# Interleave the later first-layer node tiles with the cross-partition sort steps, and loosen the ordering of the edge-block copies

A Trainium2 kernel in raw Bass, reviewed for correctness before it was run.

## The reference

~~~python
import numpy as np
import jax
import jax.numpy as jnp
def _softmax(x, axis=-1):
    return jax.nn.softmax(x, axis=axis)
def _gelu(x):
    return jax.nn.gelu(x, approximate=True)
def _silu(x):
    return jax.nn.silu(x)
def _sigmoid(x):
    return jax.nn.sigmoid(x)
def _layernorm(x, axis=-1, eps=1e-05):
    m = jnp.mean(x, axis=axis, keepdims=True)
    v = jnp.var(x, axis=axis, keepdims=True)
    return (x - m) / jnp.sqrt(v + eps)
def _scatter_add(tgt, idx, src, axis=0):
    return tgt.at[idx].add(src)
def _segment_sum(src, seg, n):
    return jax.ops.segment_sum(src, seg, n)
kernel_name = 'mk_gnn_ffn_d1_gnn_r8_647cb0'
def setup_inputs(seed: int=0):
    np.random.seed(seed)
    _w = jnp.asarray
    def _rec_inputs():
        import jax
        import jax.numpy as jnp
        _gk = jax.random.key(seed)
        x = -0.0003713 + 1 * jax.random.normal(jax.random.fold_in(_gk, 1), (6250, 256), jnp.float32)
        src = jax.random.randint(jax.random.fold_in(_gk, 2), (100000,), 0, 6250, jnp.int32)
        dst = jnp.minimum((6250 * jax.random.uniform(jax.random.fold_in(_gk, 3), (100000,)) ** 2.0).astype(jnp.int32), 49999)
        _o = jnp.argsort(dst, stable=True)
        src = src[_o]
        dst = dst[_o]
        return (x, src, dst)
    x, src, dst = _rec_inputs()
    def _L0_gnn_setup():
        import jax, jax.numpy as jnp
        import numpy as np
        N_NODES = 6250
        N_EDGES = 100000
        D_IN = 256
        D_HID = 256
        D_OUT = 256
        key = jax.random.key(seed)
        k_x, k_e, k_w1, k_wm = jax.random.split(key, 4)
        input_matrix = jax.random.normal(k_x, (N_NODES, D_IN), dtype=jnp.float32)
        adjacency_coo_matrix = jax.random.randint(k_e, (2, N_EDGES), 0, N_NODES, dtype=jnp.int32)
        fc_w = jax.random.normal(k_w1, (D_IN, D_HID), dtype=jnp.float32) * (1.0 / np.sqrt(D_IN))
        fc_b = jnp.zeros((D_HID,), dtype=jnp.float32)
        lim = np.sqrt(6.0 / (D_IN + D_HID + D_OUT)).astype(np.float32)
        weights_matrix = jax.random.uniform(k_wm, (D_IN + D_HID, D_OUT), dtype=jnp.float32, minval=-lim, maxval=lim)
        return {'input_matrix': input_matrix, 'adjacency_coo_matrix': adjacency_coo_matrix, 'fc_w': fc_w, 'fc_b': fc_b, 'weights_matrix': weights_matrix}
    _L0_gnn_all = _L0_gnn_setup()
    _L0_gnn_in = {k: v for k, v in _L0_gnn_all.items() if k in ('fc_w', 'fc_b', 'weights_matrix')}
    del _L0_gnn_all
    def _L0_ffn_setup():
        import jax, jax.numpy as jnp
        import numpy as np
        TOP_K = 2
        LN_EPS = 1e-05
        key = jax.random.key(seed)
        ks = jax.random.split(key, 8)
        B, S, D, E, H = (16, 1024, 256, 8, 1024)
        x = jax.random.normal(ks[0], (B, S, D), dtype=jnp.float32)
        Wr = jax.random.normal(ks[1], (D, E), dtype=jnp.float32) * 0.1
        br = jnp.zeros((E,), dtype=jnp.float32)
        ln_g = jnp.ones((E, D), dtype=jnp.float32)
        ln_b = jnp.zeros((E, D), dtype=jnp.float32)
        W1 = jax.random.normal(ks[2], (E, D, H), dtype=jnp.float32) * (1.0 / np.sqrt(D))
        b1 = jnp.zeros((E, H), dtype=jnp.float32)
        W2 = jax.random.normal(ks[3], (E, H, D), dtype=jnp.float32) * (1.0 / np.sqrt(H))
        b2 = jnp.zeros((E, D), dtype=jnp.float32)
        return {'x': x, 'Wr': Wr, 'br': br, 'ln_g': ln_g, 'ln_b': ln_b, 'W1': W1, 'b1': b1, 'W2': W2, 'b2': b2}
    _L0_ffn_all = _L0_ffn_setup()
    _L0_ffn_in = {k: v for k, v in _L0_ffn_all.items() if k in ('Wr', 'br', 'ln_g', 'ln_b', 'W1', 'b1', 'W2', 'b2')}
    del _L0_ffn_all
    return {'x': x, 'src': src, 'dst': dst, 'L0_gnn_fc_w': _L0_gnn_in['fc_w'], 'L0_gnn_fc_b': _L0_gnn_in['fc_b'], 'L0_gnn_weights_matrix': _L0_gnn_in['weights_matrix'], 'L0_ffn_Wr': _L0_ffn_in['Wr'], 'L0_ffn_br': _L0_ffn_in['br'], 'L0_ffn_ln_g': _L0_ffn_in['ln_g'], 'L0_ffn_ln_b': _L0_ffn_in['ln_b'], 'L0_ffn_W1': _L0_ffn_in['W1'], 'L0_ffn_b1': _L0_ffn_in['b1'], 'L0_ffn_W2': _L0_ffn_in['W2'], 'L0_ffn_b2': _L0_ffn_in['b2']}
def reference(x, src, dst, L0_gnn_fc_w, L0_gnn_fc_b, L0_gnn_weights_matrix, L0_ffn_Wr, L0_ffn_br, L0_ffn_ln_g, L0_ffn_ln_b, L0_ffn_W1, L0_ffn_b1, L0_ffn_W2, L0_ffn_b2):
    import jax
    import jax.numpy as jnp
    def _L0_gnn_ref(input_matrix, adjacency_coo_matrix, fc_w, fc_b, weights_matrix):
        import jax, jax.numpy as jnp
        import numpy as np
        N_NODES = 6250
        N_EDGES = 100000
        D_IN = 256
        D_HID = 256
        D_OUT = 256
        n_nodes = input_matrix.shape[0]
        edge_src = adjacency_coo_matrix[0]
        edge_trg = adjacency_coo_matrix[1]
        neighbors = input_matrix[edge_trg]
        neighbors_repr = jax.nn.relu(neighbors @ fc_w + fc_b)
        aggregated = jax.ops.segment_max(neighbors_repr, edge_src, num_segments=n_nodes)
        aggregated = jnp.maximum(aggregated, 0.0)
        concat = jnp.concatenate([input_matrix, aggregated], axis=1)
        return concat @ weights_matrix
    def _L0_ffn_ref(x, Wr, br, ln_g, ln_b, W1, b1, W2, b2):
        import jax, jax.numpy as jnp
        import numpy as np
        TOP_K = 2
        LN_EPS = 1e-05
        B, S, D = x.shape
        N = B * S
        xt = x.reshape(N, D)
        logits = xt @ Wr + br
        probs = jax.nn.softmax(logits, axis=-1)
        top_p, top_idx = jax.lax.top_k(probs, TOP_K)
        weights = top_p / top_p.sum(axis=-1, keepdims=True)
        mu = xt.mean(axis=-1, keepdims=True)
        var = ((xt - mu) ** 2).mean(axis=-1, keepdims=True)
        xn = (xt - mu) * jax.lax.rsqrt(var + LN_EPS)
        xe = xn[None, :, :] * ln_g[:, None, :] + ln_b[:, None, :]
        h = jax.nn.gelu(jnp.einsum('end,edh->enh', xe, W1) + b1[:, None, :], approximate=False)
        y = jnp.einsum('enh,ehd->end', h, W2) + b2[:, None, :]
        y_tok = jnp.transpose(y, (1, 0, 2))
        sel = jnp.take_along_axis(y_tok, top_idx[:, :, None], axis=1)
        out = (weights[:, :, None] * sel).sum(axis=1)
        return out.reshape(B, S, D)
    edge_index = jnp.stack([src, dst])
    x = x + _L0_gnn_ref(_layernorm(x, axis=-1), edge_index, L0_gnn_fc_w, L0_gnn_fc_b, L0_gnn_weights_matrix)
    x = x + _L0_ffn_ref(_layernorm(x, axis=-1)[None], L0_ffn_Wr, L0_ffn_br, L0_ffn_ln_g, L0_ffn_ln_b, L0_ffn_W1, L0_ffn_b1, L0_ffn_W2, L0_ffn_b2)[0]
    return x
_drawn_inputs = setup_inputs
def setup_inputs(seed=0):
    import zlib
    import numpy as np
    out = dict(_drawn_inputs(seed))
    spreads = {'L0_gnn_fc_b': (0.0, 0.1),
     'L0_ffn_br': (0.0, 0.1),
     'L0_ffn_ln_g': (1.0, 0.2),
     'L0_ffn_ln_b': (0.0, 0.312),
     'L0_ffn_b1': (0.0, 0.306),
     'L0_ffn_b2': (0.0, 0.1)}
    factors = {}
    for name, (base, spread) in spreads.items():
        noise = np.random.default_rng([zlib.crc32(name.encode()), seed]).standard_normal(out[name].shape)
        drawn = base * np.exp(spread * noise) if base else spread * noise
        out[name] = jnp.asarray(drawn.astype(out[name].dtype))
    for name, factor in factors.items():
        out[name] = (out[name] * factor).astype(out[name].dtype)
    return out
~~~

## The kernel before

This version passed the check below.

Parts that the change does not touch are left out, as marked.

~~~python
from contextlib import ExitStack
import concourse.bass as bass
from concourse import mybir
F32 = mybir.dt.float32
F16 = mybir.dt.float16
BF16 = mybir.dt.bfloat16
I32 = mybir.dt.int32
ALU = mybir.AluOpType
ACT = mybir.ActivationFunctionType
AX = mybir.AxisListType
P = 128
N_NODES = 6250
N_EDGES = 100000
D = 256
DC = D // P
E = 8
H = 1024
HC = H // P
EPS = 1e-5
NT = -(-N_NODES // P)
G = 7
NG = NT // G
TAIL = N_NODES - (NT - 1) * P
SORT_F = 1024
SRC_P, SRC_F = 125, 800
DST_BITS = 13
LEVELS = 17
FREE_LEVELS = 10
W = -(-N_EDGES // P)
HALF = 17
GTURNS = W // (2 * HALF)
ZERO_ROW = W * P
FT = 256
SUB = FT // P
REGION = 6528
FTILES = (2 * N_NODES + E * (FT - 1)) // FT
SLOT_ROWS = E * REGION + FT + 2 * P
TRASH = E * REGION + FT
ROW = D + 2
ACC_PAD = NT * P
ACC_ROWS = ACC_PAD + P
WS = 64.0
XB = 4
PK_W = 2 * (DC * H + HC * D) // 2
PK_G = PK_W
PK_B = PK_G + DC
PK_B1 = PK_B + DC
PK_B2 = PK_B1 + HC
PACK = PK_B2 + D
PARAMS = PACK - PK_W
assert NG * G == NT and GTURNS * 2 * HALF == W and SRC_P * SRC_F == N_EDGES
assert FTILES % XB == 0
C_IDENT = 0
C_TRI = C_IDENT + P
C_ONES = C_TRI + P
C_IOTA = C_ONES + P
C_SIGN = C_IOTA + P
C_EXP = C_SIGN + LEVELS - FREE_LEVELS + 1
C_EBASE = C_EXP + G * E
C_VALID = C_EBASE + G * E
C_TRASH = C_VALID + NT
C_TRASH2 = C_TRASH + NT
C_TOKEN = C_TRASH2 + NT
C_TILE = C_TOKEN + NT
C_PADID = C_TILE + FTILES
C_ALL = C_PADID + 1
EDGE_STEPS = 13
TAB_STEPS = 21
CR_DIAG = 3
CR_DONE = 10
FTAB_STEPS = 28
RANK_AT = 14
EXP_AT = 15
ROUTE_STEPS = 39
SORT_TURN_AT = []
_n = 4 + FREE_LEVELS * (FREE_LEVELS + 1)
for _m in range(1, LEVELS - FREE_LEVELS + 1):
    SORT_TURN_AT += [_n + 1, _n + 1 + 2 * _m]
    _n = SORT_TURN_AT[-1] + 2 * FREE_LEVELS
SORT_DONE = _n
_flips = FREE_LEVELS * (FREE_LEVELS + 1) // 2
SORT_TURN_FROM = []
for _m in range(1, LEVELS - FREE_LEVELS + 1):
    SORT_TURN_FROM += [(_flips + 1) % 2, (_flips + 1 + 1 + _m) % 2]
    _flips += 1 + 1 + _m + 1 + FREE_LEVELS
SORT_ENDS_IN = _flips % 2
def constants():
    import numpy as np
    c = np.zeros((P, C_ALL), np.float32)
    p = np.arange(P)
    c[:, C_IDENT:C_IDENT + P] = np.eye(P)
    c[:, C_TRI:C_TRI + P] = p[:, None] < p[None, :]
    c[:, C_ONES:C_ONES + P] = 1
    c[:, C_IOTA:C_IOTA + P] = p[None, :]
    sign = [1 - 2 * ((p >> (lv - FREE_LEVELS)) & 1) for lv in range(FREE_LEVELS, LEVELS + 1)]
    c[:, C_SIGN] = sign[0]
    for j in range(1, len(sign)):
        c[:, C_SIGN + j] = sign[j - 1] * sign[j]
    c[:, C_EXP:C_EXP + G * E] = np.tile(np.arange(E), G)
    c[:, C_EBASE:C_EBASE + G * E] = np.tile(np.arange(E) * REGION, G)
    node = np.arange(NT)[None, :] * P + p[:, None]
    c[:, C_VALID:C_VALID + NT] = node < N_NODES
    c[:, C_TRASH:C_TRASH + NT] = (node >= N_NODES) * (TRASH + p[:, None])
    c[:, C_TRASH2:C_TRASH2 + NT] = (node >= N_NODES) * (TRASH + P + p[:, None])
    c[:, C_TOKEN:C_TOKEN + NT] = node
    c[:, C_TILE:C_TILE + FTILES] = np.arange(FTILES)
    c[:, C_PADID] = ACC_PAD + p
    return c
def gnn_moe_kernel(nc, x, src, dst, fc, fc_b, w_bot, wr, br, params, w1, w2, const, out, scratch_kind="Internal"):
    ctx = ExitStack()
    with ctx:
        def sb(name, shape, dt=F32):
            return ctx.enter_context(nc.sbuf_tensor(name, shape, dt))
        def sem(name):
            return ctx.enter_context(nc.semaphore(name))
        def dram(name, shape, dt=F32):
            return nc.dram_tensor(name, shape, dt, kind=scratch_kind).ap()
        h_dram = dram("h_rows", [NT * P, D])
        key_dram = dram("sorted_keys", [P * SORT_F])
        hist = dram("history", [ZERO_ROW + 1, D])
        slots = dram("slots", [SLOT_ROWS, ROW])
        acc = dram("acc", [ACC_ROWS, D])
        packs = dram("packs", [E, P, PACK])
        bank = [ctx.enter_context(nc.psum_tensor(f"bank{i}", [P, 512], F32)) for i in range(8)]
        cst = sb("cst", [P, C_ALL])
        ident = cst[:, C_IDENT:C_IDENT + P]
        tri = cst[:, C_TRI:C_TRI + P]
        ones = cst[:, C_ONES:C_ONES + P]
        iota = cst[:, C_IOTA:C_IOTA + P]
        X = sb("X", [P, NT, D])
        fc_sb = sb("fc_sb", [P, DC, 2 * D])
        fcb_sb = sb("fcb_sb", [1, 2 * D])
        wb_sb = sb("wb_sb", [P, DC, D])
        wr_sb = sb("wr_sb", [P, DC, E])
        br_sb = sb("br_sb", [P, E])
        rs0 = sb("rs0", [P, NT])
        nb0 = sb("nb0", [P, NT])
        eps = sb("eps", [P, 1])
        keyA = sb("keyA", [P, SORT_F])
# ... lines 140 to 155 left out
        POOL_WORDS = 22400
        pool = sb("pool", [P, POOL_WORDS])
        class Area:
            def __init__(self):
                self.at = 0
            def take(self, *shape, dt=F32):
# ... lines 162 to 168 left out
                if dt != F32:
                    a = a.bitcast(dt)
                if len(shape) > 1:
                    names = "abc"[:len(shape)]
                    a = a.rearrange(f"p ({' '.join(names)}) -> p {' '.join(names)}",
                                    **{k: s for k, s in zip(names, shape)})
                return a
        a0 = Area()
        xn0 = a0.take(G, D)
        xT0 = a0.take(G, DC, P)
        h0 = a0.take(G, D)
        st0 = a0.take(G, 6)
# ... lines 181 to 343 left out
        def pick(pe, at, t):
            pe.wait_ge(s_ohs, 1 + at + (t + 1))
            pe.wait_ge(s_agg, 1 + at + max(t - 1, 0))
            pe.matmul(bank[2 + t % 2][:, 0:D], ohs[:, t, :], carry[:, :], start=True, stop=True).then_inc(s_cm2, 1)
        def graph(pe, at, t):
            pe.wait_ge(s_aTc, 1 + at + (t + 1))
            pe.wait_ge(s_x2, 1 + at + max(t - 1, 0))
            for c in range(DC):
                mm = pe.matmul(bank[6 + t % 2][:, 0:D], aggT[:, t, c * P:(c + 1) * P], wb_sb[:, c, :],
                               start=c == 0, stop=c == DC - 1)
            mm.then_inc(s_my, 1)
        def logits(pe, k, at, t):
            pe.wait_ge(s_xiTc, 1 + at + (t + 1))
            if t == 0:
                pe.wait_ge(s_agg, 1 + at + G)
            for c in range(DC):
                mm = pe.matmul(bank[2][:, t * E:(t + 1) * E], xinT[:, t, c * P:(c + 1) * P], wr_sb[:, c, :],
                               start=c == 0, stop=c == DC - 1)
            mm.then_inc(s_lg, 1)
        def stats(v, a, s_in, st, s_bn, at, t):
            v.wait_ge(s_in, 1 + at + (t + 1))
# ... lines 365 to 434 left out
        def _(sp):
# ... lines 436 to 442 left out
            sp.dma_start(X[0:TAIL, NT - 1, :], x[full:N_NODES, :]).then_inc(s_xt, 16)
            sp.dma_start(fc_sb[:, :, :], fc.rearrange("(k p) n -> p k n", p=P)).then_inc(s_w, 16)
            sp.dma_start(fcb_sb[:, :], fc_b).then_inc(s_w, 16)
            sp.dma_start(wb_sb[:, :, :], w_bot.rearrange("(k p) n -> p k n", p=P)).then_inc(s_w, 16)
            sp.dma_start(wr_sb[:, :, :], wr.rearrange("(k p) n -> p k n", p=P)).then_inc(s_w, 16)
            sp.dma_start(br_sb[:, :], br).then_inc(s_w, 16)
            with sp.Fori(0, NG) as k:
                sp.wait_ge(s_h0, G * k + G)
                sp.dma_start(h_tiles[:, bass.ds(k * G, G), :], h0).then_inc(s_hst, 16)
            sp.wait_ge(s_sort, SORT_DONE)
            sp.dma_start(key_dram.rearrange("(p f) -> p f", p=P), keys[SORT_ENDS_IN][:, :]).then_inc(s_kout, 16)
# ... lines 454 to 459 left out
            def store_history(k, half):
                sp.wait_ge(s_state, 1 + 2 * HALF * k + HALF * (half + 1))
                sp.dma_start(hist_cols[:, bass.ds(2 * HALF * k + HALF * half, HALF), :],
                             state[half]).then_inc(s_hist[half], 16)
            def load_weights(k, part):
# ... lines 465 to 467 left out
                sp.dma_start(a, w[bass.ds(k, 1)].rearrange("e p k h -> p (e k) h")).then_inc(s_wl, 16)
            sp.wait_ge(s_hst, 16 * NG)
            def prepare(k, first=False):
                load_weights(k, 0)
                if not first:
# ... lines 473 to 508 left out
            for b in range(2, XB):
                load_slots(b, b)
            with sp.Fori(0, FTILES // XB - 1) as t:
                for b in range(XB):
                    sp.wait_ge(s_yt, 1 + SUB * (t * XB + b) + SUB)
# ... lines 514 to 521 left out
            sp.wait_ge(s_out, 16)
            sp.wait_ge(s_hst, 16 * NG)
            sp.wait_ge(s_wst, 16 * E)
            sp.wait_ge(s_acc0, 16 * (NG + 1))
        @block.gpsimd
        def _(pool_e):
# ... lines 528 to 530 left out
            acc_bound = pool_e.to_reg(ACC_ROWS - 1)
            pool_e.wait_ge(s_hst, 16 * NG)
            def gather_half(k, half, first=False):
                pool_e.wait_ge(s_blk, 2 * k + (half + 1))
                pool_e.sem_inc(s_pool_on, 1)
                for u in range(HALF):
                    if not first:
                        pool_e.wait_ge(s_state, 1 + 2 * HALF * k + (HALF * (half - 1) + u + 1))
                        pool_e.sem_inc(s_pool_on, 1)
                    pool_e.indirect_dma_start(
                        ring[:, u, :], None, h_dram, bass.IndirectOffsetOnAxis(iblk[half][:, u:u + 1], 0),
                        bounds_check=h_bound, oob_is_err=True).then_inc(s_g[u], 16)
            gather_half(0, 0, first=True)
            gather_half(0, 1)
            with pool_e.Fori(1, GTURNS) as k:
                gather_half(k, 0)
                gather_half(k, 1)
            def gather_ends(k):
# ... lines 549 to 551 left out
                for t in range(G):
                    pool_e.indirect_dma_start(
                        end[:, t, :], None, hist, bass.IndirectOffsetOnAxis(nidx[:, t:t + 1], 0),
                        bounds_check=hist_bound, oob_is_err=True).then_inc(s_end[t], 16)
            def scatter_rows(k):
                pool_e.wait_ge(s_route, 1 + (k + 1) * ROUTE_STEPS)
                for t in range(G):
                    pool_e.wait_ge(s_row, (k * G + (t + 1)) * 2)
                    pool_e.sem_inc(s_pool_on, 1)
                    for r in range(2):
                        pool_e.indirect_dma_start(
                            slots, bass.IndirectOffsetOnAxis(pos_i[:, r, t:t + 1], 0), rows[r][:, t, :], None,
                            bounds_check=slot_bound, oob_is_err=True).then_inc(s_scat, 16)
            pool_e.wait_ge(s_hist[0], 16 * GTURNS)
            pool_e.wait_ge(s_hist[1], 16 * GTURNS)
            pool_e.wait_ge(s_zst, 16)
            gather_ends(0)
            with pool_e.Fori(0, NG - 1) as k:
                gather_ends(k + 1)
                scatter_rows(k)
            scatter_rows(NG - 1)
            pool_e.wait_ge(s_acc0, 16 * (NG + 1))
            def add_rows(t, first=False):
                for b in range(XB):
                    for s in range(SUB):
                        pool_e.wait_ge(s_yw, SUB * (t * XB + b) + (s + 1))
                        if not (first and b == 0 and s == 0):
                            pool_e.wait_ge(s_add, 16 * (SUB * (t * XB + b) + s))
                        pool_e.sem_inc(s_pool_on, 1)
                        pool_e.indirect_dma_start(
                            acc, bass.IndirectOffsetOnAxis(xs[b][:, s, D:D + 1].bitcast(I32), 0), yw[:, s, :], None,
                            bounds_check=acc_bound, oob_is_err=True, compute_op=ALU.add).then_inc(s_add, 16)
            add_rows(0, first=True)
            with pool_e.Fori(1, FTILES // XB) as t:
                add_rows(t)
        @block.scalar
        def _(act):
            for s in from_one["act"]:
                act.sem_inc(s, 1)
            def group0(k, first=False):
                act.wait_ge(s_nb0, NG)
                for t in range(G):
                    n = k * G + t
                    act.activation(xn0[:, t, :], X[:, bass.ds(n, 1), :].rearrange("p n d -> p (n d)"), ACT.Identity,
                                   bias=nb0[:, bass.ds(n, 1)], scale=rs0[:, bass.ds(n, 1)]).then_inc(s_xn0, 1)
                if not first:
                    act.wait_ge(s_hst, 16 * k)
                for t in range(G):
                    act.wait_ge(s_t0, k * G + (t + 1))
                    act.copy(xT0[:, t, :, :].rearrange("p k q -> p (k q)"), bank[t % 2][:, 0:D]).then_inc(s_xT0, 1)
                    if t >= 1:
                        hidden(k, t - 1)
                hidden(k, G - 1)
            def hidden(k, t):
                n = k * G + t
                act.wait_ge(s_m0, k * G + (t + 1))
                act.activation(h0[:, t, :], bank[2 + t % 3][:, 0:D], ACT.Relu).then_inc(s_h0, 1)
                act.activation(X[:, bass.ds(n, 1), :].rearrange("p n d -> p (n d)"), bank[2 + t % 3][:, D:2 * D],
                               ACT.Copy).then_inc(s_b0, 1)
            with act.Fori(0, NG) as k:
                act.wait_ge(s_mv0, k * G + G)
                act.wait_ge(s_eps, 1)
                act.activation(sd0, mv0[:, :, 1], ACT.Sqrt, bias=eps[:, 0:1]).then_inc(s_sd0, 1)
            group0(0, first=True)
            with act.Fori(1, NG) as k:
                group0(k)
            for m in range(2 * (LEVELS - FREE_LEVELS)):
                to = keys[1 - SORT_TURN_FROM[m]]
                for q in range(2):
                    act.wait_ge(s_st, 2 * m + q + 1)
                    act.copy(to[:, q * 512:(q + 1) * 512], bank[5 + q][:, :]).then_inc(s_sc, 1)
            def blocks(k, half):
                act.wait_ge(s_state, 1 + 2 * HALF * k)
                at = 2 * HALF * k + HALF * half
                act.copy(fblk[half], same[:, bass.ds(at, HALF)])
                act.copy(iblk[half], idx[:, bass.ds(at, HALF)]).then_inc(s_blk, 1)
            def high(k, part):
                w1h, w1l, w2h, w2l = halves(wpk)
                dst_ = w1h if part == 0 else w2h
                a = wld.rearrange("p (k h) -> p k h", k=DC if part == 0 else HC)
                act.wait_ge(s_wl, 48 * k + (32 if part == 0 else 48))
                act.activation(dst_, a, ACT.Copy, scale=WS).then_inc(s_hi, 1)
            act.wait_ge(s_edge_t, EDGE_STEPS)
            with act.Fori(0, E) as k:
                blocks(k, 0)
                blocks(k, 1)
                high(k, 0)
                high(k, 1)
            with act.Fori(E, GTURNS) as k:
                blocks(k, 0)
                blocks(k, 1)
            act.wait_ge(s_crm, 2)
            act.copy(carry[:, :], bank[7][:, 0:D]).then_inc(s_cr, 1)
            act.wait_ge(s_tab, TAB_STEPS)
            act.copy(nidx, hrow[:, 0:G]).then_inc(s_nblk, 1)
            def nodes(k, first=False, last=False):
                for t in range(G):
                    act.wait_ge(s_ohT, k * G + (t + 1))
                    act.copy(ohs[:, t, :], bank[t % 2][:, 0:P]).then_inc(s_ohs, 1)
                for t in range(G):
                    act.wait_ge(s_aT, k * G + (t + 1))
                    act.copy(aggT[:, t, :], bank[4 + t % 2][:, 0:D]).then_inc(s_aTc, 1)
                if not last:
                    act.wait_ge(s_agg, 1 + k * G + G)
                    act.copy(nidx, hrow[:, bass.ds(k * G + G, G)]).then_inc(s_nblk, 1)
                act.wait_ge(s_mv2, k * G + G)
                act.activation(sd2, mv2[:, :, 1], ACT.Sqrt, bias=eps[:, 0:1]).then_inc(s_sd2, 1)
                for t in range(G):
                    act.wait_ge(s_xiT, k * G + (t + 1))
                    act.copy(xinT[:, t, :], bank[t % 2][:, 0:D]).then_inc(s_xiTc, 1)
                act.wait_ge(s_mv3, k * G + G)
                act.activation(sd3, mv3[:, :, 1], ACT.Sqrt, bias=eps[:, 0:1]).then_inc(s_sd3, 1)
                act.wait_ge(s_nb3, k + 1)
                if not first:
                    act.wait_ge(s_scat, 16 * 2 * G * k)
                for t in range(G):
                    for r in range(2):
                        act.activation(rows[r][:, t, 0:D], xin[:, t, :], ACT.Identity, bias=nb3[:, t:t + 1],
                                       scale=rs3[:, t:t + 1]).then_inc(s_row, 1)
                act.wait_ge(s_route, 1 + k * ROUTE_STEPS + EXP_AT)
                act.activation(rv[4], rv[3], ACT.Exp).then_inc(s_exp, 1)
            nodes(0, first=True)
            with act.Fori(1, NG - 1) as k:
                nodes(k)
            nodes(NG - 1, last=True)
            def inputs(k, b, nxt=0):
                j = k * XB + b
                act.wait_ge(s_pk[b % 2], 16 * (k * (XB // 2)) + 16 * (b // 2 + 1))
                act.wait_ge(s_fT, j + 1)
                act.wait_ge(s_xl, 1 + j)
                for c in range(DC):
                    act.activation(xe[:, c, :], bank[0][:, c * FT:(c + 1) * FT], ACT.Identity,
                                   bias=pk[b % 2][:, PK_B + c:PK_B + c + 1],
                                   scale=pk[b % 2][:, PK_G + c:PK_G + c + 1]).then_inc(s_xe, 1)
            def gelus(k, b):
                j = k * XB + b
                for c in range(HC):
                    act.wait_ge(s_g1, HC * j + (2 * (c // 2) + 2))
                    act.activation(hf[:, c, :], bank[1 + c // 2][:, (c % 2) * FT:(c % 2 + 1) * FT], ACT.Gelu,
                                   bias=pk[b % 2][:, PK_B1 + c:PK_B1 + c + 1], scale=1.0 / WS).then_inc(s_gelu, 1)
            inputs(0, 0)
            with act.Fori(0, FTILES // XB - 1) as k:
                for b in range(XB):
                    gelus(k, b)
                    inputs(k + (b + 1) // XB, (b + 1) % XB)
            for b in range(XB):
                gelus(FTILES // XB - 1, b)
                if b + 1 < XB:
                    inputs(FTILES // XB - 1, b + 1)
        @block.tensor
        def _(pe):
            for s in from_one["pe"]:
                pe.sem_inc(s, 1)
            pe.wait_ge(s_w, 16 * 5)
            pe.wait_ge(s_cst, 16)
            with pe.Fori(0, NG) as k:
                def turn0(t):
                    pe.wait_ge(s_xn0, k * G + (t + 1))
                    pe.wait_ge(s_xT0, 1 + k * G + max(t - 1, 0))
                    for c in range(DC):
                        mm = pe.transpose(bank[t % 2][:, c * P:(c + 1) * P], xn0[:, t, c * P:(c + 1) * P], ident)
                    mm.then_inc(s_t0, 1)
                def product0(t):
                    pe.wait_ge(s_xT0, 1 + k * G + (t + 1))
                    pe.wait_ge(s_b0, 1 + k * G + max(t - 2, 0))
                    b = bank[2 + t % 3]
                    n = k * G + t
                    pe.matmul(b[:, :], ones[0:1, :], fcb_sb[:, :], start=True, stop=False)
                    for c in range(DC):
                        pe.matmul(b[:, :], xT0[:, t, c, :], fc_sb[:, c, :], start=False, stop=False)
                    pe.matmul(b[:, D:2 * D], ident, X[:, bass.ds(n, 1), :].rearrange("p n d -> p (n d)"),
                              start=False, stop=True).then_inc(s_m0, 1)
                turn0(0)
                for t in range(1, G):
                    turn0(t)
                    product0(t - 1)
                product0(G - 1)
            for m in range(2 * (LEVELS - FREE_LEVELS)):
                pe.wait_ge(s_sort, SORT_TURN_AT[m])
                fr = keys[SORT_TURN_FROM[m]]
                for q in range(2):
                    if m > 0:
                        pe.wait_ge(s_sc, 2 * m - 1 + q)
                    for c in range(4):
                        cc = 4 * q + c
                        mm = pe.transpose(bank[5 + q][:, c * P:(c + 1) * P], fr[:, cc * P:(cc + 1) * P], ident)
                    mm.then_inc(s_st, 1)
            def count(k, half, first=False, last=False):
                pe.wait_ge(s_ohh, 2 * k + (half + 1))
                for u in range(HALF):
                    mm = pe.matmul(bank[7][:, 0:NT], ohl[:, u, :], ohh[:, u, :],
                                   start=first and u == 0, stop=last and u == HALF - 1)
                mm.then_inc(s_cm, 1)
            count(0, 0, first=True)
            count(0, 1)
            with pe.Fori(1, GTURNS - 1) as k:
                count(k, 0)
                count(k, 1)
            count(GTURNS - 1, 0)
            count(GTURNS - 1, 1, last=True)
            pe.wait_ge(s_tab, 1)
            pe.matmul(bank[6][:, 0:NT], tri, cnt[:, :], start=True, stop=True)
            pe.matmul(bank[6][:, 64:64 + NT], ones, cnt[:, :], start=True, stop=True).then_inc(s_tabm, 1)
            pe.wait_ge(s_state, 1 + 2 * HALF * GTURNS)
            pe.wait_ge(s_cr, CR_DIAG)
            for c in range(DC):
                pe.transpose(bank[4][:, c * P:(c + 1) * P], state[1][:, HALF - 1, c * P:(c + 1) * P], ident)
            for c in range(2):
                mm = pe.matmul(bank[5][:, c * P:(c + 1) * P], ones, diag[:, c, :], start=True, stop=True)
            mm.then_inc(s_crm, 1)
            pe.wait_ge(s_cr, CR_DONE)
            for c in range(DC):
                mm = pe.transpose(bank[7][:, c * P:(c + 1) * P], cT[:, c, :], ident)
            mm.then_inc(s_crm, 1)
            pe.wait_ge(s_cr, CR_DONE + 1)
            pe.wait_ge(s_tab, TAB_STEPS)
            with pe.Fori(0, NG) as k:
                at = k * G
                pe.wait_ge(s_xiTc, 1 + at)
                pe.wait_ge(s_route, 1 + k * ROUTE_STEPS)
                for t in range(G):
                    pe.wait_ge(s_oht, at + (t + 1))
                    pe.wait_ge(s_ohs, 1 + at + max(t - 1, 0))
                    pe.transpose(bank[t % 2][:, 0:P], oht[:, t, :], ident).then_inc(s_ohT, 1)
                    if t >= 1:
                        pick(pe, at, t - 1)
                pick(pe, at, G - 1)
                for t in range(G):
                    pe.wait_ge(s_agg, 1 + at + (t + 1))
                    pe.wait_ge(s_aTc, 1 + at + max(t - 1, 0))
                    for c in range(DC):
                        mm = pe.transpose(bank[4 + t % 2][:, c * P:(c + 1) * P], agg[:, t, c * P:(c + 1) * P], ident)
                    mm.then_inc(s_aT, 1)
                    if t >= 1:
                        graph(pe, at, t - 1)
                graph(pe, at, G - 1)
                for t in range(G):
                    pe.wait_ge(s_xin, 1 + at + (t + 1))
                    if t < 2:
                        pe.wait_ge(s_ohs, 1 + at + G)
                    pe.wait_ge(s_xiTc, 1 + at + max(t - 1, 0))
                    for c in range(DC):
                        mm = pe.transpose(bank[t % 2][:, c * P:(c + 1) * P], xin[:, t, c * P:(c + 1) * P], ident)
                    mm.then_inc(s_xiT, 1)
                    if t >= 1:
                        logits(pe, k, at, t - 1)
                logits(pe, k, at, G - 1)
                pe.wait_ge(s_route, 1 + k * ROUTE_STEPS + RANK_AT)
                pe.matmul(bank[3][:, 0:G * E], tri, mk.rearrange("p g e -> p (g e)"), start=True, stop=True)
                pe.matmul(bank[3][:, 64:64 + G * E], ones, mk.rearrange("p g e -> p (g e)"),
                          start=True, stop=True).then_inc(s_rank, 1)
            def turn(k, b):
                j = k * XB + b
                pe.wait_ge(s_xs[b], 16 * k + 16)
                pe.wait_ge(s_xe, 1 + DC * j)
                for c in range(DC):
                    for s in range(SUB):
                        mm = pe.transpose(bank[0][:, c * FT + s * P:c * FT + (s + 1) * P],
                                          xs[b][:, s, c * P:(c + 1) * P], ident)
                mm.then_inc(s_fT, 1)
            def product1(k, b):
                j = k * XB + b
# ... lines 814 to 816 left out
                for h in range(HC):
                    o = bank[1 + h // 2][:, (h % 2) * FT:(h % 2 + 1) * FT]
                    n = 0
                    for c in range(DC):
                        for w, a in ((w1h, xeh), (w1h, xel), (w1l, xeh)):
                            mm = pe.matmul(o, w[:, c, h * P:(h + 1) * P], a[:, c, :],
                                           start=n == 0, stop=n == 3 * DC - 1)
                            n += 1
                    mm.then_inc(s_g1, 1)
            def product2(k, b):
                j = k * XB + b
                _, _, w2h, w2l = halves(pk[b % 2])
                pe.wait_ge(s_yt, 1 + SUB * j)
                for h in range(HC):
                    if h % 2 == 0:
                        pe.wait_ge(s_hl, (HC // 2) * j + (h // 2 + 1))
                    for s in range(SUB):
                        for i, (a, w) in enumerate(((hh, w2h), (hh, w2l), (hl, w2h))):
                            mm = pe.matmul(bank[5 + s][:, 0:D], a[:, h, s * P:(s + 1) * P], w[:, h, :],
                                           start=h == 0 and i == 0, stop=h == HC - 1 and i == 2)
                        if h == HC - 1:
                            mm.then_inc(s_g2, 1)
            turn(0, 0)
            with pe.Fori(0, FTILES // XB - 1) as k:
# ... lines 841 to 850 left out
        def _(v):
# ... lines 852 to 861 left out
            with v.Fori(0, NG) as k:
# ... lines 863 to 871 left out
                v.wait_ge(s_sd0, 1 + k + 1)
                v.reciprocal(rs0[:, bass.ds(k * G, G)], sd0).then_inc(s_rs0, 1)
                v.wait_ge(s_rs0, k + 1)
                v.scalar_tensor_tensor(out=nb0[:, bass.ds(k * G, G)], in0=mv0[:, :, 0], scalar=-1.0,
                                       in1=rs0[:, bass.ds(k * G, G)], op0=ALU.mult, op1=ALU.mult).then_inc(s_nb0, 1)
            n = [0]
            def step(ins, wait=True):
                n[0] += 1
                ins.then_inc(s_sort, 1)
# ... lines 881 to 891 left out
            def split(a, j):
                return a[:, :].rearrange("p (n t j) -> p n t j", t=2, j=j)
            def exchange(j, mirror=False):
                nonlocal cur, nxt
                a, b = split(cur, j), split(nxt, j)
# ... lines 897 to 899 left out
                else:
                    low, high_r = a[:, :, 0, :], a[:, :, 1, :]
                    high, low_r = high_r, low
                step(v.tensor_tensor(b[:, :, 0, :], low, high_r, ALU.min), wait=False)
                step(v.tensor_tensor(b[:, :, 1, :], high, low_r, ALU.max))
                cur, nxt = nxt, cur
# ... lines 906 to 930 left out
            m = [0]
            def tab(ins, wait=True):
                m[0] += 1
                ins.then_inc(s_edge_t, 1)
                if wait:
                    v.wait_ge(s_edge_t, m[0])
            v.wait_ge(s_kin, 48)
            v.wait_ge(s_hst, 16 * NG)
            kw = keyB[:, 0:W].bitcast(I32)
            sk = keyA[:, 0:W].bitcast(I32)
            ext = small[:, 0, 0:2].bitcast(I32)
            SRC_MASK = (1 << 14) - 1
            tab(v.tensor_scalar(idx[:, :], kw, (1 << DST_BITS) - 1, None, ALU.bitwise_and), wait=False)
            tab(v.tensor_scalar(sk, kw, DST_BITS, SRC_MASK, ALU.logical_shift_right, ALU.bitwise_and), wait=False)
            tab(v.tensor_scalar(ext, key_ext[:, :].bitcast(I32), DST_BITS, SRC_MASK, ALU.logical_shift_right,
                                ALU.bitwise_and), wait=False)
            tab(v.memset(same[:, 0:1], 0.0), wait=False)
            tab(v.memset(state[1][:, HALF - 1, :], 0.0), wait=False)
            tab(v.tensor_copy(iota_b[:, :], iota))
            tab(v.tensor_tensor(same[:, 1:W], sk[:, 1:W], sk[:, 0:W - 1], ALU.is_equal), wait=False)
            tab(v.tensor_tensor(small[:, 1, 0:1], sk[:, 0:1], ext[:, 0:1], ALU.is_equal), wait=False)
            tab(v.tensor_tensor(small[:, 1, 1:2], ext[:, 1:2], ext[:, 0:1], ALU.is_equal), wait=False)
            tab(v.tensor_scalar(kw, sk, 127, None, ALU.bitwise_and))
            tab(v.tensor_copy(lo[:, :], kw))
# ... lines 955 to 957 left out
            def onehots(k, half):
# ... lines 959 to 962 left out
                v.tensor_tensor(ohh, iota_b[:, 0:NT].unsqueeze(1).to_broadcast([P, HALF, NT]),
                                hi[:, bass.ds(at, HALF)].unsqueeze(2).to_broadcast([P, HALF, NT]),
                                ALU.is_equal).then_inc(s_ohh, 1)
            def scan(k, half, first=False):
                for u in range(HALF):
                    if u == 0:
# ... lines 969 to 971 left out
                    v.wait_ge(s_g[u], 32 * k + 16 * (half + 1))
                    v.wait_ge(s_state, 1 + 2 * HALF * k + (HALF * half + u))
                    prev = state[half][:, u - 1, :] if u else state[1 - half][:, HALF - 1, :]
                    v.scalar_tensor_tensor(out=state[half][:, u, :], in0=prev, scalar=fblk[half][:, u:u + 1],
                                           in1=ring[:, u, :], op0=ALU.mult, op1=ALU.max).then_inc(s_state, 1)
            def low(k, part):
                w1h, w1l, w2h, w2l = halves(wpk)
# ... lines 979 to 981 left out
                v.scalar_tensor_tensor(out=lo_, in0=a, scalar=WS, in1=hi_, op0=ALU.mult,
                                       op1=ALU.subtract).then_inc(s_lo, 1)
            def turn(k, first=False):
                for half in range(2):
                    onehots(k, half)
# ... lines 987 to 995 left out
            c = [0]
            def nt(ins, wait=True):
                c[0] += 1
                ins.then_inc(s_tab, 1)
# ... lines 1000 to 1009 left out
            nt(v.scalar_tensor_tensor(out=endp, in0=cnt[:, :], scalar=-1.0, in1=start, op0=ALU.add, op1=ALU.add),
               wait=False)
            nt(v.tensor_scalar(nz, cnt[:, :], 0.0, None, ALU.is_gt))
            ROUND = 12582912.0
# ... lines 1014 to 1026 left out
            r = [0]
            def cr(ins, wait=True):
                r[0] += 1
                ins.then_inc(s_cr, 1)
                if wait:
                    v.wait_ge(s_cr, r[0])
            cr(v.tensor_tensor(small[:, 1, 2:3], small[:, 1, 0:1], small[:, 1, 1:2], ALU.mult))
            cr(v.tensor_scalar(diag[:, 0, :], ident, small[:, 1, 2:3], None, ALU.mult), wait=False)
            cr(v.tensor_scalar(diag[:, 1, :], ident, small[:, 1, 0:1], None, ALU.mult), wait=False)
            assert r[0] == CR_DIAG
            v.wait_ge(s_crm, 1)
            cr(v.tensor_copy(rowa, bank[5][:, 0:P]), wait=False)
            cr(v.tensor_copy(rowc, bank[5][:, P:2 * P]), wait=False)
            cr(v.memset(bT[:, :, 0:1], 0.0))
            for q in range(DC):
                cr(v.tensor_tensor(bT[:, q, 1:P], bank[4][:, q * P:q * P + P - 1], rowc[:, 1:P], ALU.mult))
                cr(v.tensor_tensor_scan(cT[:, q, :], rowa, bT[:, q, :], 0.0, ALU.mult, ALU.max), wait=False)
            assert r[0] == CR_DONE, r[0]
            v.wait_ge(s_crm, 2)
# ... lines 1046 to 1053 left out
            for s in range(2):
                v.tensor_copy(padrow[:, s, D:D + 1].bitcast(I32), cst[:, C_PADID:C_PADID + 1]).then_inc(s_padr, 1)
            def nodes(k, first=False):
                at = k * G
                for t in range(G):
                    v.tensor_scalar(oht[:, t, :], iota, psel[:, bass.ds(at + t, 1)], None,
                                    ALU.is_equal).then_inc(s_oht, 1)
                for t in range(G):
                    v.wait_ge(s_end[t], 16 * k + 16)
                    v.wait_ge(s_cm2, at + (t + 1))
                    v.tensor_tensor(agg[:, t, :], end[:, t, :], bank[2 + t % 2][:, 0:D], ALU.max).then_inc(s_agg, 1)
                for t in range(G):
                    xt = X[:, bass.ds(at + t, 1), :].rearrange("p n d -> p (n d)")
# ... lines 1067 to 1125 left out
            def split_hidden(k, b):
                j = k * XB + b
                for q in range(HC // 2):
# ... lines 1129 to 1132 left out
                    v.tensor_tensor(lq, a, hq, ALU.subtract).then_inc(s_hl, 1)
            def results(k, b, first=False):
                j = k * XB + b
                for s in range(SUB):
# ... lines 1137 to 1161 left out
_INS = ["x", "src", "dst", "fc", "fc_b", "w_bot", "wr", "br", "params", "w1", "w2", "const"]
# ... lines 1163 to 1182 left out
def kernel(**inputs):
# ... lines 1184 to 1188 left out
    args = [nc.dram_tensor(f"in_{n}", laid[n].shape, _mybir.dt.from_np(laid[n].dtype), kind="ExternalInput").ap()
            for n in _INS]
    args.append(nc.dram_tensor("out_x", (N_NODES, D), F32, kind="ExternalOutput").ap())
# ... lines 1192 to 1195 left out
~~~

## The change

The change keeps the first four groups of the first-layer node pass ahead of the edge sort. It spreads the remaining 21 tiles, three at a time, between the transposing steps of the sort, so that ScalarE and TensorE have work while VectorE runs the in-partition sort stages. The per-group helpers become per-tile helpers driven by a list of `(k, t)` pairs. In the gather phase, each half-block copy of flags and indices now waits only for the scan that last used its half, so the next gathers can start earlier.

~~~diff
--- before.py
+++ after.py
@@ -32,8 +32,9 @@
 ZERO_ROW = W * P
 FT = 256
 SUB = FT // P
 REGION = 6528
+EARLY = 4
 FTILES = (2 * N_NODES + E * (FT - 1)) // FT
 SLOT_ROWS = E * REGION + FT + 2 * P
 TRASH = E * REGION + FT
 ROW = D + 2
@@ -83,8 +84,11 @@
 for _m in range(1, LEVELS - FREE_LEVELS + 1):
     SORT_TURN_FROM += [(_flips + 1) % 2, (_flips + 1 + 1 + _m) % 2]
     _flips += 1 + 1 + _m + 1 + FREE_LEVELS
 SORT_ENDS_IN = _flips % 2
+_late = [divmod(_t, G) for _t in range(EARLY * G, NT)]
+_each = -(-len(_late) // (LEVELS - FREE_LEVELS))
+LATE_TILES = [_late[_m * _each:(_m + 1) * _each] for _m in range(LEVELS - FREE_LEVELS)]
 def constants():
     import numpy as np
     c = np.zeros((P, C_ALL), np.float32)
     p = np.arange(P)
@@ -587,42 +591,52 @@
         @block.scalar
         def _(act):
             for s in from_one["act"]:
                 act.sem_inc(s, 1)
-            def group0(k, first=False):
-                act.wait_ge(s_nb0, NG)
-                for t in range(G):
-                    n = k * G + t
-                    act.activation(xn0[:, t, :], X[:, bass.ds(n, 1), :].rearrange("p n d -> p (n d)"), ACT.Identity,
-                                   bias=nb0[:, bass.ds(n, 1)], scale=rs0[:, bass.ds(n, 1)]).then_inc(s_xn0, 1)
-                if not first:
-                    act.wait_ge(s_hst, 16 * k)
-                for t in range(G):
-                    act.wait_ge(s_t0, k * G + (t + 1))
-                    act.copy(xT0[:, t, :, :].rearrange("p k q -> p (k q)"), bank[t % 2][:, 0:D]).then_inc(s_xT0, 1)
-                    if t >= 1:
-                        hidden(k, t - 1)
-                hidden(k, G - 1)
+            def normalize0(k, t):
+                n = k * G + t
+                act.activation(xn0[:, t, :], X[:, bass.ds(n, 1), :].rearrange("p n d -> p (n d)"), ACT.Identity,
+                               bias=nb0[:, bass.ds(n, 1)], scale=rs0[:, bass.ds(n, 1)]).then_inc(s_xn0, 1)
+            def turned0(k, t):
+                act.wait_ge(s_t0, k * G + (t + 1))
+                act.copy(xT0[:, t, :, :].rearrange("p k q -> p (k q)"), bank[t % 2][:, 0:D]).then_inc(s_xT0, 1)
             def hidden(k, t):
                 n = k * G + t
                 act.wait_ge(s_m0, k * G + (t + 1))
                 act.activation(h0[:, t, :], bank[2 + t % 3][:, 0:D], ACT.Relu).then_inc(s_h0, 1)
                 act.activation(X[:, bass.ds(n, 1), :].rearrange("p n d -> p (n d)"), bank[2 + t % 3][:, D:2 * D],
                                ACT.Copy).then_inc(s_b0, 1)
+            def tiles0(tiles):
+                for k, t in tiles:
+                    normalize0(k, t)
+                for i, (k, t) in enumerate(tiles):
+                    turned0(k, t)
+                    if i >= 1:
+                        hidden(*tiles[i - 1])
+                hidden(*tiles[-1])
             with act.Fori(0, NG) as k:
                 act.wait_ge(s_mv0, k * G + G)
                 act.wait_ge(s_eps, 1)
                 act.activation(sd0, mv0[:, :, 1], ACT.Sqrt, bias=eps[:, 0:1]).then_inc(s_sd0, 1)
-            group0(0, first=True)
-            with act.Fori(1, NG) as k:
-                group0(k)
+            act.wait_ge(s_nb0, NG)
+            tiles0([(0, t) for t in range(G)])
+            with act.Fori(1, EARLY) as k:
+                act.wait_ge(s_hst, 16 * k)
+                tiles0([(k, t) for t in range(G)])
             for m in range(2 * (LEVELS - FREE_LEVELS)):
                 to = keys[1 - SORT_TURN_FROM[m]]
                 for q in range(2):
                     act.wait_ge(s_st, 2 * m + q + 1)
                     act.copy(to[:, q * 512:(q + 1) * 512], bank[5 + q][:, :]).then_inc(s_sc, 1)
-            def blocks(k, half):
-                act.wait_ge(s_state, 1 + 2 * HALF * k)
+                if m % 2 == 1:
+                    late = LATE_TILES[m // 2]
+                    for k, t in late:
+                        if t == 0:
+                            act.wait_ge(s_hst, 16 * k)
+                    tiles0(late)
+            def blocks(k, half, first=False):
+                if not first:
+                    act.wait_ge(s_state, 1 + 2 * HALF * k + HALF * (half - 1))
                 at = 2 * HALF * k + HALF * half
                 act.copy(fblk[half], same[:, bass.ds(at, HALF)])
                 act.copy(iblk[half], idx[:, bass.ds(at, HALF)]).then_inc(s_blk, 1)
             def high(k, part):
@@ -631,12 +645,16 @@
                 a = wld.rearrange("p (k h) -> p k h", k=DC if part == 0 else HC)
                 act.wait_ge(s_wl, 48 * k + (32 if part == 0 else 48))
                 act.activation(dst_, a, ACT.Copy, scale=WS).then_inc(s_hi, 1)
             act.wait_ge(s_edge_t, EDGE_STEPS)
-            with act.Fori(0, E) as k:
+            blocks(0, 0, first=True)
+            blocks(0, 1, first=True)
+            high(0, 0)
+            high(0, 1)
+            with act.Fori(1, E) as k:
                 blocks(k, 0)
+                high(k, 0)
                 blocks(k, 1)
-                high(k, 0)
                 high(k, 1)
             with act.Fori(E, GTURNS) as k:
                 blocks(k, 0)
                 blocks(k, 1)
@@ -703,30 +721,32 @@
             for s in from_one["pe"]:
                 pe.sem_inc(s, 1)
             pe.wait_ge(s_w, 16 * 5)
             pe.wait_ge(s_cst, 16)
-            with pe.Fori(0, NG) as k:
-                def turn0(t):
-                    pe.wait_ge(s_xn0, k * G + (t + 1))
-                    pe.wait_ge(s_xT0, 1 + k * G + max(t - 1, 0))
-                    for c in range(DC):
-                        mm = pe.transpose(bank[t % 2][:, c * P:(c + 1) * P], xn0[:, t, c * P:(c + 1) * P], ident)
-                    mm.then_inc(s_t0, 1)
-                def product0(t):
-                    pe.wait_ge(s_xT0, 1 + k * G + (t + 1))
-                    pe.wait_ge(s_b0, 1 + k * G + max(t - 2, 0))
-                    b = bank[2 + t % 3]
-                    n = k * G + t
-                    pe.matmul(b[:, :], ones[0:1, :], fcb_sb[:, :], start=True, stop=False)
-                    for c in range(DC):
-                        pe.matmul(b[:, :], xT0[:, t, c, :], fc_sb[:, c, :], start=False, stop=False)
-                    pe.matmul(b[:, D:2 * D], ident, X[:, bass.ds(n, 1), :].rearrange("p n d -> p (n d)"),
-                              start=False, stop=True).then_inc(s_m0, 1)
-                turn0(0)
-                for t in range(1, G):
-                    turn0(t)
-                    product0(t - 1)
-                product0(G - 1)
+            def turn0(k, t):
+                pe.wait_ge(s_xn0, k * G + (t + 1))
+                pe.wait_ge(s_xT0, 1 + k * G + max(t - 1, 0))
+                for c in range(DC):
+                    mm = pe.transpose(bank[t % 2][:, c * P:(c + 1) * P], xn0[:, t, c * P:(c + 1) * P], ident)
+                mm.then_inc(s_t0, 1)
+            def product0(k, t):
+                pe.wait_ge(s_xT0, 1 + k * G + (t + 1))
+                pe.wait_ge(s_b0, 1 + k * G + max(t - 2, 0))
+                b = bank[2 + t % 3]
+                n = k * G + t
+                pe.matmul(b[:, :], ones[0:1, :], fcb_sb[:, :], start=True, stop=False)
+                for c in range(DC):
+                    pe.matmul(b[:, :], xT0[:, t, c, :], fc_sb[:, c, :], start=False, stop=False)
+                pe.matmul(b[:, D:2 * D], ident, X[:, bass.ds(n, 1), :].rearrange("p n d -> p (n d)"),
+                          start=False, stop=True).then_inc(s_m0, 1)
+            def tiles0(tiles):
+                for i, (k, t) in enumerate(tiles):
+                    turn0(k, t)
+                    if i >= 1:
+                        product0(*tiles[i - 1])
+                product0(*tiles[-1])
+            with pe.Fori(0, EARLY) as k:
+                tiles0([(k, t) for t in range(G)])
             for m in range(2 * (LEVELS - FREE_LEVELS)):
                 pe.wait_ge(s_sort, SORT_TURN_AT[m])
                 fr = keys[SORT_TURN_FROM[m]]
                 for q in range(2):
@@ -735,8 +755,10 @@
                     for c in range(4):
                         cc = 4 * q + c
                         mm = pe.transpose(bank[5 + q][:, c * P:(c + 1) * P], fr[:, cc * P:(cc + 1) * P], ident)
                     mm.then_inc(s_st, 1)
+                if m % 2 == 1:
+                    tiles0(LATE_TILES[m // 2])
             def count(k, half, first=False, last=False):
                 pe.wait_ge(s_ohh, 2 * k + (half + 1))
                 for u in range(HALF):
                     mm = pe.matmul(bank[7][:, 0:NT], ohl[:, u, :], ohh[:, u, :],
~~~

## The check

The check is the build for the chip, then a run in the instruction-level simulator with its race detector on. The run must end, and the outputs must be finite and agree with the reference within bounds. The ways it can end:

A. it passes
B. a data race: two accesses to the same memory (SBUF, PSUM or DRAM) that nothing orders, a PSUM bank conflict among them
C. a semaphore race: a wait that different increments can meet, or an increment or clear that is not ordered with a wait and can change what the wait sees
D. deadlock or hang: instructions wait on each other for ever, whether the build finds the cycle, the simulator stops, or the run times out
E. NaN or inf turns up in an output or on the way
F. wrong values: finite, but they differ from the reference by more than the check allows
G. a read of memory that was never written or still holds another tile's data, or an access out of bounds
H. the build refuses the kernel: no space, an operand or instruction that the hardware rules do not allow, or a check of the builder such as low-precision accumulation
I. the chip stops the program with an error

## The review, before the run

**Constants.** NT = 49, G = NG = 7 and EARLY = 4, so `_late` holds tiles 28..48. `LEVELS - FREE_LEVELS` is 7 and `_each` is 3. The batches are:
- [0] (4,0)(4,1)(4,2)
- [1] (4,3)(4,4)(4,5)
- [2] (4,6)(5,0)(5,1)
- [3] (5,2)(5,3)(5,4)
- [4] (5,5)(5,6)(6,0)
- [5] (6,1)(6,2)(6,3)
- [6] (6,4)(6,5)(6,6)

Every late tile appears once and in order. Batches [2] and [4] straddle a group boundary.

**h0 reuse, the least trusted place.** ScalarE writes `h0[:, t]` in `hidden`. SP stores a whole group with `sp.wait_ge(s_h0, G * k + G)`, then `sp.dma_start(h_tiles[...], h0).then_inc(s_hst, 16)`. Group k may overwrite `h0` only when `s_hst` has reached 16·k.

The new code places that guard ahead of the whole batch: `for k, t in late: if t == 0: act.wait_ge(s_hst, 16 * k)`, then `tiles0(late)`.

Batch [0] waits for 64. That is the stores of groups 0..3, whose 28 tiles are complete, so it passes. Batch [1] contains no t = 0.

Batch [2] runs after m = 5. It contains (5,0), so ScalarE waits for `s_hst >= 80`, which needs the store of group 4. SP issues that store only at `s_h0 >= 7*4 + 7 = 35`.

At this point ScalarE has finished 28 + 3 + 3 = 34 tiles, so `s_h0` is 34. The 35th increment comes from `hidden(4, 6)`, which is in this same batch and behind the wait. ScalarE therefore waits for SP, and SP waits for ScalarE.

No other shown line increments `s_hst`. Its final waits of `16 * NG` match exactly seven stores, so no spare 16 can rescue the wait.

The rest stops too. TensorE stands in `turn0(4, 6)` on `s_xn0 >= 35`, because `normalize0(4, 6)` is also behind the wait. VectorE cannot get the next `s_sc` values from the sort copies. Batch [4] has the same cycle: it waits for 96 before (5,5) and (5,6) exist. The old code was safe because a group began only after the whole previous group had been issued.

**Checked and found safe.**
- `xn0` slot t is rewritten only after ScalarE has waited on `s_t0` for the previous tile in that slot.
- `xT0` slot t is rewritten after the `s_m0` wait of the previous group.
- Banks 0 and 1: `turn0` waits `1 + k*G + max(t-1, 0)` on `s_xT0`. Across the boundary, (5,0) needs (4,6) copied out, and ScalarE issues that copy first.
- Banks 2 to 4: `product0(5, 0)` reuses bank 2 after (4,6) and waits `s_b0 >= 36`, meaning 35 tiles evacuated. ScalarE issues `hidden(4, 6)` before it needs `s_m0` for (5,0), so this order has no cycle of its own.
- The sort transposes use banks 5 and 6, and the tiles use 0 to 4, so they do not collide.
- ScalarE and TensorE place the batches at the same m (`m % 2 == 1`) and in the same tile order.
- The `X` write-back in `hidden` follows the `s_m0` of the matmul that read it.
- `blocks(k, half)` now waits `1 + 34k + 17*(half-1)`. Half 0 waits for scan (k-1, 0) and half 1 for scan (k-1, 1). Those scans wait on `s_g`, so the gathers reading `iblk[half]` have also ended. Skipping the wait for k = 0 is right, since nothing has used the blocks.
- `high(k, 0)` before `blocks(k, 1)` keeps the order of the `s_hi` and `s_blk` increments.
- VectorE still holds the edge phase behind `v.wait_ge(s_hst, 16 * NG)`.
- The tile arithmetic is unchanged, and the plain Python integers for k suit `bass.ds` and the wait values.

Nothing before m = 5 looks unordered, so the stop should come first.

Chances: A 1%, B 1%, C 1%, D 95%, E 0%, F 1%, G 0%, H 1%, I 0%.

Forecast: D

## The result

The version deadlocked.

~~~text
DeadlockException: Deadlock detected!
simulate(): machine quiescent with 25 timeline(s) still parked — deadlock:
  core 0 I-1454: parked on SemWait { wait: SyncWait { sync_type: semaphore, id: 119, ant_name: Some("h_stored"), wait_mode: sem_ge_imm, wait_value: Some(80), wait_reg: None }, receive_overhead_ns: 8 }
  core 0 I-1455: parked on DeviceAcquire { device: Engine { engine: Activation, component: WAIT_STAGE }, role: OTHER, parts: DeviceParts { mask: 65535, mode: 0 } }
  core 0 I-1456: parked on DeviceAcquire { device: Engine { engine: Activation, component: WAIT_STAGE }, role: OTHER, parts: DeviceParts { mask: 65535, mode: 0 } }
  core 0 I-1458: parked on DeviceAcquire { device: Engine { engine: Activation, component: WAIT_STAGE }, role: OTHER, parts: DeviceParts { mask: 65535, mode: 0 } }
  core 0 I-1460: parked on DeviceAcquire { device: Engine { engine: Activation, component: WAIT_STAGE }, role: OTHER, parts: DeviceParts { mask: 65535, mode: 0 } }
  core 0 I-1462: parked on DeviceAcquire { device: Engine { engine: Activation, component: WAIT_STAGE }, role: OTHER, parts: DeviceParts { mask: 65535, mode: 0 } }
  core 0 I-1463: parked on DeviceAcquire { device: Engine { engine: Activation, component: WAIT_STAGE }, role: OTHER, parts: DeviceParts { mask: 65535, mode: 0 } }
  core 0 I-1465: parked on DeviceAcquire { device: Engine { engine: Activation, component: WAIT_STAGE }, role: OTHER, parts: DeviceParts { mask: 65535, mode: 0 } }
  core 0 I-1467: parked on DeviceAcquire { device: Engine { engine: Activation, component: WAIT_STAGE }, role: OTHER, parts: DeviceParts { mask: 65535, mode: 0 } }
  core 0 I-1473: parked on DeviceAcquire { device: Engine { engine: Activation, component: ISSUE_QUEUE }, role: OTHER, parts: DeviceParts { mask: 65535, mode: 0 } }
  core 0 I-2410: parked on SemWait { wait: SyncWait { sync_type: semaphore, id: 113, ant_name: Some("xn0"), wait_mode: sem_ge_imm, wait_value: Some(35), wait_reg: None }, receive_overhead_ns: 12 }
  core 0 I-4364: parked on SemWait { wait: SyncWait { sync_type: semaphore, id: 122, ant_name: Some("sort_turned_copied"), wait_mode: sem_ge_imm, wait_value: Some(14), wait_reg: None }, receive_overhead_ns: 7 }
  core 0 I-4365: parked on DeviceAcquire { device: Engine { engine: DVE, component: WAIT_STAGE }, role: OTHER, parts: DeviceParts { mask: 65535, mode: 0 } }
  core 0 I-4367: parked on DeviceAcquire { device: Engine { engine: DVE, component: WAIT_STAGE }, role: OTHER, parts: DeviceParts { mask: 65535, mode: 0
~~~

## The repair

A later version passed the same check. Against the failing version:

~~~diff
--- before.py
+++ after.py
@@ -596,49 +596,46 @@
                 n = k * G + t
                 act.activation(xn0[:, t, :], X[:, bass.ds(n, 1), :].rearrange("p n d -> p (n d)"), ACT.Identity,
                                bias=nb0[:, bass.ds(n, 1)], scale=rs0[:, bass.ds(n, 1)]).then_inc(s_xn0, 1)
             def turned0(k, t):
                 act.wait_ge(s_t0, k * G + (t + 1))
                 act.copy(xT0[:, t, :, :].rearrange("p k q -> p (k q)"), bank[t % 2][:, 0:D]).then_inc(s_xT0, 1)
             def hidden(k, t):
                 n = k * G + t
                 act.wait_ge(s_m0, k * G + (t + 1))
+                if t == 0 and not (isinstance(k, int) and k == 0):
+                    act.wait_ge(s_hst, 16 * k)
                 act.activation(h0[:, t, :], bank[2 + t % 3][:, 0:D], ACT.Relu).then_inc(s_h0, 1)
                 act.activation(X[:, bass.ds(n, 1), :].rearrange("p n d -> p (n d)"), bank[2 + t % 3][:, D:2 * D],
                                ACT.Copy).then_inc(s_b0, 1)
             def tiles0(tiles):
                 for k, t in tiles:
                     normalize0(k, t)
                 for i, (k, t) in enumerate(tiles):
                     turned0(k, t)
                     if i >= 1:
                         hidden(*tiles[i - 1])
                 hidden(*tiles[-1])
             with act.Fori(0, NG) as k:
                 act.wait_ge(s_mv0, k * G + G)
                 act.wait_ge(s_eps, 1)
                 act.activation(sd0, mv0[:, :, 1], ACT.Sqrt, bias=eps[:, 0:1]).then_inc(s_sd0, 1)
             act.wait_ge(s_nb0, NG)
             tiles0([(0, t) for t in range(G)])
             with act.Fori(1, EARLY) as k:
-                act.wait_ge(s_hst, 16 * k)
                 tiles0([(k, t) for t in range(G)])
             for m in range(2 * (LEVELS - FREE_LEVELS)):
                 to = keys[1 - SORT_TURN_FROM[m]]
                 for q in range(2):
                     act.wait_ge(s_st, 2 * m + q + 1)
                     act.copy(to[:, q * 512:(q + 1) * 512], bank[5 + q][:, :]).then_inc(s_sc, 1)
                 if m % 2 == 1:
-                    late = LATE_TILES[m // 2]
-                    for k, t in late:
-                        if t == 0:
-                            act.wait_ge(s_hst, 16 * k)
-                    tiles0(late)
+                    tiles0(LATE_TILES[m // 2])
             def blocks(k, half, first=False):
                 if not first:
                     act.wait_ge(s_state, 1 + 2 * HALF * k + HALF * (half - 1))
                 at = 2 * HALF * k + HALF * half
                 act.copy(fblk[half], same[:, bass.ds(at, HALF)])
                 act.copy(iblk[half], idx[:, bass.ds(at, HALF)]).then_inc(s_blk, 1)
             def high(k, part):
                 w1h, w1l, w2h, w2l = halves(wpk)
                 dst_ = w1h if part == 0 else w2h
~~~

## Which parts matter

Each of these was run through the same check:

- only the part of the repair at lines 605 to 605 (from `act.activation(h0[:, t, :], bank[2 + t % 3][:, 0:D], ACT.Relu).then_in`) of the failing version: deadlocked, as before
- only the part of the repair at lines 623 to 623 (from `act.wait_ge(s_hst, 16 * k)`) of the failing version: failed with a data race ("RaceCondition: Single-core race (core 0) / WRITE(pool) without proper synchronization with prior op READ(pool) that updates h_stored to 16, but this WRITE only waited on h_stored >= 0. The prior op is SDMA packets on HWDGE queue of SP (qSPDynamicHW) engines 0,1,2,3,4,5,6,7,8,9,10,11,12,13,14,15 (#10 on engine 0). / Prior Instruction I-77 :  SP DMACopy out=[dt.float32@h_rows_set:R[SP_tmp_75][[256, 128], [32768, 7], [1, 256]], R64[SP_bcreg1_lo:SP_bcreg1_hi]] in=[dt.float32@pool_set+3584:[[22400, 128], [256, 7], [1, 256]], R64[SP_bcreg1_lo:SP_bcreg1_hi]] qu")
- only the part of the repair at lines 631 to 635 (from `late = LATE_TILES[m // 2]`) of the failing version: failed with a data race ("RaceCondition: Single-core race (core 0) / WRITE(pool) without proper synchronization with prior op READ(pool) that updates h_stored to 64, but this WRITE only waited on h_stored >= 48. The prior op is SDMA packets on HWDGE queue of SP (qSPDynamicHW) engines 0,1,2,3,4,5,6,7,8,9,10,11,12,13,14,15 (#13 on engine 0). / Prior Instruction I-77 :  SP DMACopy out=[dt.float32@h_rows_set:R[SP_tmp_75][[256, 128], [32768, 7], [1, 256]], R64[SP_bcreg1_lo:SP_bcreg1_hi]] in=[dt.float32@pool_set+3584:[[22400, 128], [256, 7], [1, 256]], R64[SP_bcreg1_lo:SP_bcreg1_hi]] q")
- the repair without its part at lines 605 to 605 (from `act.activation(h0[:, t, :], bank[2 + t % 3][:, 0:D], ACT.Relu).then_in`) of the failing version: failed with a data race ("RaceCondition: Single-core race (core 0) / WRITE(pool) without proper synchronization with prior op READ(pool) that updates h_stored to 16, but this WRITE only waited on h_stored >= 0. The prior op is SDMA packets on HWDGE queue of SP (qSPDynamicHW) engines 0,1,2,3,4,5,6,7,8,9,10,11,12,13,14,15 (#10 on engine 0). / Prior Instruction I-77 :  SP DMACopy out=[dt.float32@h_rows_set:R[SP_tmp_75][[256, 128], [32768, 7], [1, 256]], R64[SP_bcreg1_lo:SP_bcreg1_hi]] in=[dt.float32@pool_set+3584:[[22400, 128], [256, 7], [1, 256]], R64[SP_bcreg1_lo:SP_bcreg1_hi]] qu")
- the repair without its part at lines 623 to 623 (from `act.wait_ge(s_hst, 16 * k)`) of the failing version: passed the check
- the repair without its part at lines 631 to 635 (from `late = LATE_TILES[m // 2]`) of the failing version: deadlocked, as before

## Why

**The lines.** ScalarE writes the hidden rows into `h0`, one slot per t. SP stores a whole group with `sp.wait_ge(s_h0, G * k + G)` and then a DMA that adds 16 to `s_hst`. Group k may overwrite `h0` only once `s_hst` has reached 16·k.

The change puts that guard at the head of a batch: `if t == 0:` / `act.wait_ge(s_hst, 16 * k)`, and only then `tiles0(late)`. The late tiles are cut in threes, while a group has G = 7 tiles. The third batch is therefore (4,6), (5,0), (5,1), and its guard for (5,0) stands ahead of the last tile of group 4.

**The cycle, in code order.** Before this batch ScalarE has finished 28 early tiles and two batches of three, so `s_h0` is 34.

- ScalarE does the copies of m = 5, then waits for `s_hst >= 16 * 5 = 80`. Its later instructions include `normalize0(4, 6)` and `hidden(4, 6)`, which would make `s_h0` 35.
- SP, in trip k = 4, waits for `s_h0 >= 7 * 4 + 7 = 35`. Its next instruction is the fifth store, the one that would bring `s_hst` to 80.

ScalarE waits for SP's store, and SP waits for an increment that ScalarE issues only after that wait.

**The message.** I-1454 is parked on "h_stored" with value 80, and other Activation instructions are parked behind it. I-2410 waits for "xn0" to reach 35. That is TensorE's `turn0(4, 6)`, since 4·7 + 7 = 35, and its producer `normalize0(4, 6)` lies behind the same guard. The wait for 14 on "sort_turned_copied", with DVE instructions parked behind it, needs the copies of m = 6. ScalarE adds two per m and has issued twelve. The printed message is cut off and shows no parked SP instruction; SP's place follows from the code.

By the same count, batch (5,5), (5,6), (6,0) would wait for 96 with only 40 tiles done, while SP needs 42 for that store. The run stopped before it.

**The repair.** It removes the guard from the batch head (lines 631 to 635) and puts it into `hidden`, just before the first `h0` write of a group (line 605). In the third batch `hidden(4, 6)` now comes before `hidden(5, 0)`. So `s_h0` reaches 35, the store runs, and the wait for 80 can be met.

The runs of parts divide the work:

- Line 605 alone still deadlocks, and so does the repair without lines 631 to 635. Removing the batch guard is what breaks the cycle.
- Lines 631 to 635 alone give a data race: a write that waited only for 48 against a store that brings `h_stored` to 64. The store reads `pool_set+3584`, which is `h0`, since `xn0` and `xT0` take 1792 words each ahead of it. This is group 4 overwriting rows that group 3's store may still be reading.
- The repair without line 605 gives the same kind of race at an earlier group, 0 against 16: group 1 against group 0's store. The guard in `hidden` is therefore needed for safety.
- The repair without the removal at line 623 passes. That early-loop wait becomes redundant once `hidden` waits for itself; it had no part in the deadlock. Removing it alone gives a race.

Lines 605 and 631 to 635 together are a real cure: the ordering that `h0` needs is kept, at a place where the producer has already been issued.

**Not settled.** Whether removing the wait at line 623 saves time is not shown. The new `blocks` waits and the moved `high(k, 0)` are unchanged in the repaired version, which passed.

## On a chip

A chip would hang here too, because the code asks ScalarE and SP to wait for each other whatever the timing. The Trainium skill, "Debugging Trainium Hangs", lists an unsatisfiable set of semaphore waits as a cause of kernel hangs and gives the execute timeout as what a hung execute ends in; no chip run is shown.

## The review in hindsight

The review named the fault, the trip and the values 80 and 35 that the message then printed. The deciding step was listing the seven batches with real tile numbers and noting that "Batches [2] and [4] straddle a group boundary." It then compared the guard's 80 with the 34 tiles finished and found the 35th increment "in this same batch and behind the wait". It also placed TensorE at `turn0(4, 6)` on 35 and VectorE behind the sort copies, as the parked list shows.

One line under "Checked and found safe." covers less than that heading says. "`high(k, 0)` before `blocks(k, 1)` keeps the order of the `s_hi` and `s_blk` increments" checks increment order only. The move also puts the wait on `s_wl` ahead of the `s_blk` increment, and that possible stall was not traced. The repaired version keeps this order and passed.

## What to carry to other kernels

When work that was issued in whole groups is cut into batches of another size, list the batches and look for one that straddles a group boundary. A reuse guard put at the head of such a batch can stand in front of the very work that lets it be met. Place the guard directly before the first overwrite of the buffer, and count what the waiting engine has issued by then against what the releasing engine needs. Do not merely delete the guard: here that turned the deadlock into a data race on the same buffer.
